# A change to a kernel

A Trainium2 kernel in Tile. Each change is traced through the code before it is run; then its result is given, and at the end why.

## The inputs

From the reference program:

~~~python
kernel_name = 'mk_gnn_resnorm_d2_gnn_r8_4a3870'
~~~

The reference program's inputs, by name, type and shape:

~~~text
x: float32 [12500, 64]
src: int32 [200000]
dst: int32 [200000]
edge_attr_32: float32 [200000, 32]
edge_type_8: int32 [200000]
L0_gnn_u: float32 [16, 32]
L0_gnn_W1: float32 [192, 64]
L0_gnn_b1: float32 [64]
L0_gnn_W2: float32 [160, 64]
L0_gnn_b2: float32 [64]
L1_gnn_fc_weight: float32 [8, 64, 64]
L1_gnn_attn_weight: float32 [8, 128, 1]
~~~

## The kernel

This version passes the check below.

~~~python
from contextlib import ExitStack
import concourse.bass as bass
import concourse.tile as tile
from concourse import mybir
from concourse._compat import with_exitstack
from concourse.bass import ds
from concourse.masks import make_identity
F32 = mybir.dt.float32
BF16 = mybir.dt.bfloat16
I32 = mybir.dt.int32
AF = mybir.ActivationFunctionType
OP = mybir.AluOpType
AX = mybir.AxisListType
ENG = mybir.EngineType
PSUM = bass.MemoryType.PSUM
N, E, D, DE, NR = 12500, 200000, 64, 32, 8
P = 125
EC = 128
NT = N // P
KS = 4
RE = KS * EC
S = 2
K = S * KS
RQ = 4
NCE = -(-E // EC)
NRE = -(-NCE // KS)
NRUN = -(-NRE // RQ) * RQ
NC = NRUN * KS
NG = -(-NRE // S)
W = 96
NWIN = (N + W - 1) // W
LATE = 1
NS = NG + LATE
NQ1 = 4
Q = 3 * NR + 1
C = D + 1
EPS = 1e-5
@with_exitstack
def gnn_kernel(ctx: ExitStack, tc, x, xT, src, dstp, dst, et, eaT, u, W1, b1, W2, b2, fc, aw, out):
    nc = tc.nc
    consts = ctx.enter_context(tc.tile_pool(name="consts", bufs=1))
    keep = ctx.enter_context(tc.tile_pool(name="keep", bufs=1))
    dram = ctx.enter_context(tc.tile_pool(name="dram", bufs=1, space=bass.MemoryType.DRAM))
    fixed = ctx.enter_context(tc.tile_pool(name="fixed", bufs=1, space=PSUM))
    a_tab = dram.tile([N + W, D], F32, name="a_tab")
    b_tab = dram.tile([N, D], F32, name="b_tab")
    z_tab = dram.tile([N * NR, D + 1], F32, name="z_tab")
    d_tab = dram.tile([N + W, Q], BF16, name="d_tab")
    x1_tab = dram.tile([N, D], F32, name="x1_tab")
    bases = dram.tile([3, NRUN], F32, name="bases")
    rel_tab = dram.tile([NRUN, RE], BF16, name="rel_tab")
    ident = consts.tile([128, 128], F32, name="ident")
    make_identity(nc, ident)
    none = consts.tile([P, 1], F32, name="none")
    nc.vector.memset(none, 0.0)
    eps = consts.tile([P, 1], F32, name="eps")
    nc.vector.memset(eps, EPS)
    iota = consts.tile([128, 128], F32, name="iota")
    nc.gpsimd.iota(iota, pattern=[[1, 128]], base=0, channel_multiplier=0,
                   allow_small_or_imprecise_dtypes=True)
    iota_p = consts.tile([128, 1], F32, name="iota_p")
    nc.gpsimd.iota(iota_p, pattern=[[0, 1]], base=0, channel_multiplier=1,
                   allow_small_or_imprecise_dtypes=True)
    minus_p = consts.tile([128, 1], F32, name="minus_p")
    nc.vector.tensor_scalar_mul(minus_p, iota_p, -1.0)
    steps = consts.tile([128, NWIN], F32, name="steps")
    nc.gpsimd.iota(steps, pattern=[[W, NWIN]], base=0, channel_multiplier=0,
                   allow_small_or_imprecise_dtypes=True)
    firsts = consts.tile([P, NT], F32, name="firsts")
    nc.gpsimd.iota(firsts, pattern=[[P, NT]], base=0, channel_multiplier=0,
                   allow_small_or_imprecise_dtypes=True)
    paces = consts.tile([1, NS], F32, name="paces")
    nc.gpsimd.iota(paces, pattern=[[P, NS]], base=0, channel_multiplier=0,
                   allow_small_or_imprecise_dtypes=True)
    ones_row = consts.tile([1, W], BF16, name="ones_row")
    nc.vector.memset(ones_row, 1.0)
    psc = fixed.tile([128, 512], F32, name="psc")
    nc.vector.tensor_copy(psc[:, :128], iota)
    iota_n, iota_r = psc[:EC, :W], psc[:EC, :NR]
    w1x = consts.tile([D, 2, D], F32, name="w1x")
    nc.sync.dma_start(w1x, W1[0:2 * D, :].rearrange("(s i) o -> i s o", s=2))
    w1u = consts.tile([DE, D], F32, name="w1u")
    nc.sync.dma_start(w1u, W1[2 * D + DE:, :])
    w2x = consts.tile([2 * D, D], F32, name="w2x")
    nc.sync.dma_start(w2x, W2[0:2 * D, :])
    w2u = consts.tile([DE, D], F32, name="w2u")
    nc.sync.dma_start(w2u, W2[2 * D:, :])
    u0 = consts.tile([DE, 1], F32, name="u0")
    nc.sync.dma_start(u0, u[0:1, :].rearrange("o c -> c o"))
    c1 = consts.tile([P, D], F32, name="c1")
    nc.sync.dma_start(c1, b1.partition_broadcast(P))
    c2 = consts.tile([P, D], F32, name="c2")
    nc.sync.dma_start(c2, b2.partition_broadcast(P))
    fcw = consts.tile([D, NR, D], F32, name="fcw")
    nc.scalar.dma_start(fcw, fc.rearrange("r i o -> i r o"))
    wsd = consts.tile([D, 2, NR], F32, name="wsd")
    src_i = keep.tile([EC, NC], I32, name="src_i")
    nc.scalar.dma_start(src_i, src)
    et_i = keep.tile([EC, NC], I32, name="et_i")
    nc.scalar.dma_start(et_i, et)
    dst_i = keep.tile([EC, NC], I32, name="dst_i")
    nc.scalar.dma_start(dst_i, dstp)
    rel = keep.tile([EC, NC], F32, name="rel")
    base_b = keep.tile([EC, NRUN], F32, name="base_b")
    row_i = keep.tile([EC, NC], I32, name="row_i")
    nc.vector.scalar_tensor_tensor(row_i, src_i, float(NR), et_i, OP.mult, OP.add)
    base_row = keep.tile([1, NRUN], I32, name="base_row")
    count_row = keep.tile([1, NRUN], I32, name="count_row")
    runs_more = keep.tile([1, 1], I32, name="runs_more")
    slot_row = keep.tile([1, NS + 1], I32, name="slot_row")
    dqs = []
    for j in range(2):
        t = keep.tile([P, Q], BF16, name=f"dq{j}")
        nc.vector.memset(t[:, 3 * NR:], 1.0)
        dqs.append(t)
    nodes = ctx.enter_context(ExitStack())
    npool = nodes.enter_context(tc.tile_pool(name="nodes", bufs=1))
    xa = npool.tile([2 * D, N + W], F32, name="xa")
    nc.gpsimd.memset(xa[D:, :], 0.0)
    for j in range(4):
        s = slice(j * (N // 4), (j + 1) * (N // 4))
        nc.sync.dma_start(xa[:D, s], xT[:, s])
    aws = []
    for j in range(4):
        t = npool.tile([128, S, D], F32, name=f"aw{j}")
        for s in range(S):
            nc.scalar.dma_start(t[W:, s, :], W1[2 * D:2 * D + DE, :])
        aws.append(t)
    with (
        tc.tile_pool(name="pre", bufs=1) as pre,
        tc.tile_pool(name="pre2", bufs=2) as pre2,
        tc.tile_pool(name="pre_ps", bufs=2, space=PSUM) as pps,
    ):
        for c, wu in ((c1, w1u), (c2, w2u)):
            ps = pps.tile([P, 4, 2 * D], F32, tag="ab", name="ps_c")
            nc.tensor.matmul(ps[:, 0, :D], u0.to_broadcast([DE, P]), wu, start=True, stop=True)
            nc.vector.tensor_add(c, c, ps[:, 0, :D])
        for j in range(NT // 4):
            ps = pps.tile([P, 4, 2 * D], F32, tag="ab", name="ps_ab")
            for i in range(4):
                t = j * 4 + i
                nc.tensor.matmul(ps[:, i, :], xa[:D, t * P:(t + 1) * P], w1x, start=True, stop=True)
            a_s = pre2.tile([P, 4, D], F32, name="a_s", bufs=4)
            b_s = pre2.tile([P, 4, D], F32, name="b_s", bufs=4)
            nc.scalar.copy(b_s, ps[:, :, D:])
            nc.vector.tensor_add(a_s, ps[:, :, :D], c1[:, None, :].to_broadcast([P, 4, D]))
            rows = slice(j * 4 * P, (j + 1) * 4 * P)
            nc.sync.dma_start(b_tab[rows, :].rearrange("(i p) d -> p i d", p=P), b_s)
            nc.scalar.dma_start(a_tab[rows, :].rearrange("(i p) d -> p i d", p=P), a_s)
        zero = pre.tile([W, D], F32, name="zero")
        nc.vector.memset(zero, 0.0)
        nc.scalar.dma_start(a_tab[N:, :], zero)
        zero_q = pre.tile([W, Q], BF16, name="zero_q")
        nc.vector.memset(zero_q, 0.0)
        nc.scalar.dma_start(d_tab[N:, :], zero_q)
        NQ = NRUN // RQ
        dg = pre.tile([NQ, RQ, RE], I32, name="dg")
        nc.sync.dma_start(dg, dst.rearrange("(q r) e -> q r e", r=RQ))
        low = pre.tile([NQ, RQ], F32, name="low")
        nc.vector.tensor_reduce(low, dg, AX.X, OP.min)
        nc.sync.dma_start(bases[0].rearrange("(q r) -> q r", r=RQ), low)
        dr = pre.tile([NQ, RQ, RE], BF16, name="dr")
        nc.vector.tensor_sub(dr, dg, low.unsqueeze(2).to_broadcast([NQ, RQ, RE]))
        nc.sync.dma_start(rel_tab.rearrange("(q r) e -> q r e", r=RQ), dr)
        high = pre.tile([NQ, RQ], F32, name="high")
        nc.vector.tensor_reduce(high, dg, AX.X, OP.max)
        nc.vector.tensor_sub(high, high, low)
        past = pre.tile([NQ, RQ, NWIN], F32, name="past")
        nc.vector.tensor_tensor(past, steps[:NQ, None, :].to_broadcast([NQ, RQ, NWIN]),
                                high.unsqueeze(2).to_broadcast([NQ, RQ, NWIN]), OP.is_le)
        count = pre.tile([NQ, RQ], F32, name="count")
        nc.vector.tensor_reduce(count, past, AX.X, OP.add)
        nc.sync.dma_start(bases[1].rearrange("(q r) -> q r", r=RQ), count)
        begun = pre.tile([NQ, RQ, NT], F32, name="begun")
        nc.vector.tensor_tensor(begun, firsts[:NQ, None, :].to_broadcast([NQ, RQ, NT]),
                                low.unsqueeze(2).to_broadcast([NQ, RQ, NT]), OP.is_le)
        at = pre.tile([NQ, RQ], F32, name="at")
        nc.vector.tensor_reduce(at, begun, AX.X, OP.add)
        nc.vector.tensor_scalar(at, at, -1.0, float(P), OP.add, OP.mult)
        nc.sync.dma_start(bases[2].rearrange("(q r) -> q r", r=RQ), at)
        both = pre.tile([1, 3, NRUN], F32, name="both")
        nc.sync.dma_start(both, bases.rearrange("(o s) r -> o s r", o=1))
        nc.vector.tensor_copy(base_row, both[:, 0, :])
        nc.vector.tensor_copy(count_row, both[:, 1, :])
        more = pre.tile([1, 1], F32, name="more")
        nc.vector.tensor_reduce(more, both[:, 1, :], AX.X, OP.max)
        one = pre.tile([1, 1], F32, name="one")
        nc.vector.tensor_scalar(one, more, 1.5, None, OP.is_lt)
        nc.vector.tensor_scalar(more, more, 1.5, float(NRUN), OP.is_ge, OP.mult)
        nc.vector.tensor_copy(runs_more, more)
        lo = [pre.tile([1, 2 * NS], F32, name=f"lo{i}") for i in range(2)]
        for t in lo:
            nc.vector.memset(t, float(N))
        nc.vector.tensor_reduce(lo[0][:, :NG - 1], both[:, 2, S:].rearrange("o (g s) -> o g s", s=S), AX.X, OP.min)
        step = 1
        while step < NS:
            nc.vector.tensor_tensor(lo[1][:, :NS], lo[0][:, :NS], lo[0][:, step:step + NS], OP.min)
            lo.reverse()
            step *= 2
        up = [pre.tile([1, 2 * NS], F32, name=f"up{i}") for i in range(2)]
        for t in up:
            nc.vector.memset(t, float(P))
        nc.vector.scalar_tensor_tensor(up[0][:, NS:], lo[0][:, :NS], one, paces, OP.mult, OP.subtract)
        step = 1
        while step < NS:
            nc.vector.tensor_tensor(up[1][:, NS:], up[0][:, NS:], up[0][:, NS - step:2 * NS - step], OP.min)
            up.reverse()
            step *= 2
        done = pre.tile([1, NS], F32, name="done")
        nc.vector.scalar_tensor_tensor(done, up[0][:, NS:], float(P), paces, OP.min, OP.add)
        nc.vector.tensor_copy(slot_row[:, NS:], done[:, NS - 1:])
        nc.vector.tensor_scalar(slot_row[:, :NS], done, -float(P), 0.0, OP.add, OP.max)
        nc.sync.dma_start(base_b, bases[0].partition_broadcast(EC))
        nc.vector.tensor_sub(
            rel.rearrange("p (r k) -> p r k", k=KS), dst_i.rearrange("p (r k) -> p r k", k=KS),
            base_b.unsqueeze(2).to_broadcast([EC, NRUN, KS]))
        for s in range(2):
            awb = pre2.tile([D, NR, D], F32, name="awb")
            nc.scalar.dma_start(awb, aw[:, s * D:(s + 1) * D].partition_broadcast(D))
            nc.vector.tensor_mul(awb, awb, fcw)
            nc.vector.tensor_reduce(wsd[:, s, :], awb, AX.X, OP.add)
    def window_of(row, at, *engines):
        return nc.values_load(row[0:1, at], engines=engines, min_val=0, max_val=N - 1,
                              skip_runtime_bounds_check_because="a destination, so a node")
    def each_window(body):
        last = nc.values_load(runs_more[0:1, 0:1], min_val=0, max_val=NRUN)
        with tc.For_i(0, last) as r:
            n = nc.values_load(count_row[0:1, ds(r, 1)], min_val=1, max_val=NWIN)
            with tc.For_i(1, n) as w:
                body(r, w)
    def spread(psum, row, n):
        ps = psum.tile([W, n, 512], F32, name="ps_row")
        for s in range(n):
            nc.tensor.matmul(ps[:, s, :RE], ones_row, row[:, s, :], start=True, stop=True)
        return ps[:, :, :RE]
    def choose(work, rel_of, n):
        oh = work.tile([EC, n * KS, W], F32, name="oh")
        nc.vector.tensor_tensor(oh, iota_n[:, None, :].to_broadcast([EC, n * KS, W]),
                                rel_of.unsqueeze(2).to_broadcast([EC, n * KS, W]), OP.is_equal)
        return oh
    def gather(to, table, idx, chunks):
        for k in range(chunks):
            nc.gpsimd.indirect_dma_start(
                out=to[:, k, :], out_offset=None, in_=table[:, :],
                in_offset=bass.IndirectOffsetOnAxis(ap=idx[:, k:k + 1], axis=0))
        if chunks < to.shape[1]:
            nc.gpsimd.memset(to[:, chunks:, :], 0.0)
    def further(work, r, w):
        chunks = ds(r * KS, KS)
        idx = work.tile([EC, KS], I32, name="x_idx")
        nc.vector.tensor_copy(idx, src_i[:, chunks])
        rl = work.tile([EC, KS], F32, name="x_rel")
        nc.vector.tensor_scalar(rl, dst_i[:, chunks], base_b[:, ds(r, 1)], None, OP.subtract)
        nc.vector.tensor_scalar(rl, rl, steps[:, ds(w, 1)], None, OP.subtract)
        row_i = work.tile([1, RE], I32, name="x_row_i")
        nc.sync.dma_start(row_i, dst[ds(r, 1), :])
        nc.vector.tensor_scalar(row_i, row_i, base_b[0:1, ds(r, 1)], None, OP.subtract)
        row = work.tile([1, 1, RE], BF16, name="x_row")
        nc.vector.tensor_scalar(row[:, 0, :], row_i, steps[0:1, ds(w, 1)], None, OP.subtract)
        base = nc.s_assert_within(
            window_of(base_row, ds(r, 1), ENG.DVE, ENG.SP) + w * W, 0, N - 1,
            skip_runtime_bounds_check_because="the window holds a destination of the run")
        return idx, rl, row, base
    def sum0(work, psum, n, chunks, idx, rel_of, row_of, ea_of, wins_of, aw_t):
        row = row_of()
        cb = work.tile([128, n, RE], F32, name="cb", bufs=4)
        nc.sync.dma_start(cb[W:, :, :], ea_of.rearrange("r c e -> c r e"))
        for s, b in enumerate(wins_of(ENG.SP)):
            nc.sync.dma_start(aw_t[:W, s, :], a_tab[ds(b, W), :])
        bg = work.tile([EC, n * KS, D], F32, name="bg", bufs=4)
        gather(bg, b_tab, idx, chunks)
        yield
        ps_row = spread(psum, row, n)
        yield
        nc.vector.tensor_scalar(cb[:W, :, :], ps_row, iota_p[:W], None, OP.is_equal)
        yield
        pm = psum.tile([EC, n * KS, D], F32, name="pm")
        for k in range(n * KS):
            s, i = divmod(k, KS)
            nc.tensor.matmul(pm[:, k, :], cb[:, s, i * EC:(i + 1) * EC], aw_t[:, s, :], start=True, stop=True)
        oh = choose(work, rel_of, n)
        yield
        msg = work.tile([EC, n * KS, D], F32, name="msg")
        nc.vector.tensor_add(msg, pm, bg)
        nc.scalar.activation(msg, msg, AF.Relu)
        yield
        pa = psum.tile([128, n, W], F32, name="pa")
        for k in range(n * KS):
            s, i = divmod(k, KS)
            nc.tensor.matmul(pa[D:, s, :], msg[:, k, :], oh[:, k, :], start=(i == 0), stop=(i == KS - 1))
        yield
        wins = wins_of(ENG.DVE)
        yield
        for s, b in enumerate(wins):
            mine = xa[D:, ds(b, W)]
            nc.vector.tensor_add(mine, mine, pa[D:, s, :])
    def parts(work, v, to, shape):
        rest = work.tile(shape, F32, name="rest")
        nc.vector.tensor_copy(to(0), v)
        nc.vector.tensor_sub(rest, v, to(0))
        nc.vector.tensor_copy(to(1), rest)
        nc.vector.tensor_sub(to(2), rest, to(1))
    def finish0(work, psum, n0_of, dq):
        n0 = n0_of(ENG.DVE)
        yield
        xs = work.tile([2 * D, P], F32, name="xs")
        nc.vector.tensor_copy(xs, xa[:, ds(n0, P)])
        n0 = n0_of(ENG.SP)
        xn = work.tile([P, D], F32, name="xn")
        nc.sync.dma_start(xn, x[ds(n0, P), :])
        yield
        po = psum.tile([P, D], F32, name="po")
        nc.tensor.matmul(po, xs, w2x, start=True, stop=True)
        yield
        y = work.tile([P, D], F32, name="y")
        nc.vector.tensor_add(y, po, c2)
        nc.vector.scalar_tensor_tensor(y, y, 0.0, xn, OP.max, OP.add)
        st = work.tile([P, nc.vector.BN_STATS_DIM], F32, name="ln_st")
        nc.vector.bn_stats(out=st, in_=y)
        mv = work.tile([P, nc.vector.BN_AGGR_DIM], F32, name="ln_mv")
        nc.vector.bn_aggr(out=mv, in_=st)
        v = work.tile([P, 1], F32, name="ln_v1")
        nc.scalar.activation(v, mv[:, 1:2], AF.Sqrt, bias=eps)
        yield
        nc.vector.reciprocal(v, v)
        x1 = work.tile([P, D], F32, name="x1")
        nc.vector.tensor_scalar(x1, y, mv[:, 0:1], v, OP.subtract, OP.mult)
        nc.sync.dma_start(x1_tab[ds(n0, P), :], x1)
        yield
        px = psum.tile([D, P], F32, name="px")
        nc.tensor.transpose(px, x1, ident[:P, :P])
        yield
        x1T = work.tile([D, P], F32, name="x1T")
        nc.vector.tensor_copy(x1T, px)
        yield
        pz = psum.tile([P, NR, D], F32, name="pz")
        nc.tensor.matmul(pz, x1T, fcw, start=True, stop=True)
        yield
        pw = psum.tile([P, D], F32, name="pw")
        nc.tensor.matmul(pw[:, :2 * NR], x1T, wsd.rearrange("d s r -> d (s r)"), start=True, stop=True)
        yield
        z = work.tile([P, NR, D + 1], F32, name="z")
        nc.scalar.copy(z[:, :, :D], pz)
        nc.vector.tensor_copy(z[:, :, D], pw[:, :NR])
        nc.sync.dma_start(
            z_tab[ds(n0 * NR, P * NR), :].rearrange("(p r) c -> p (r c)", r=NR),
            z.rearrange("p r c -> p (r c)"))
        parts(work, pw[:, NR:2 * NR], lambda i: dq[:, i * NR:(i + 1) * NR], [P, NR])
        nc.sync.dma_start(d_tab[ds(n0, P), :], dq)
    def slot(i):
        return lambda engine: nc.values_load(
            slot_row[0:1, i:i + 1], engines=[engine], min_val=0, max_val=N - P,
            skip_runtime_bounds_check_because="the first node of a tile")
    def span(g):
        n = min(S, NRE - g * S)
        return n, min(n * KS, NCE - g * K), slice(g * K, g * K + n * KS)
    def row_load(work, g):
        def load():
            n = span(g)[0]
            row = work.tile([1, n, RE], BF16, name="row", bufs=4)
            nc.sync.dma_start(row, rel_tab[g * S:g * S + n, :].rearrange("(o s) e -> o s e", o=1))
            return row
        return load
    def wins_load(g):
        return lambda engine: [window_of(base_row, slice(g * S + s, g * S + s + 1), engine) for s in range(span(g)[0])]
    def all_of(pieces):
        for _ in pieces:
            pass
    class Banks:
        def __init__(self, pool, tags={}, **bufs):
            self.pool, self.tags, self.bufs = pool, tags, bufs
        def tile(self, shape, dt, name):
            return self.pool.tile(shape, dt, name=name, tag=self.tags.get(name, name), bufs=self.bufs.get(name, 1))
    groups, slots = {}, {}
    def group(g):
        if 0 <= g < NG:
            next(groups[g], None)
    def node(i):
        if 0 <= i < NS:
            next(slots[i], None)
    with (
        tc.tile_pool(name="l0", bufs=2) as work,
        tc.tile_pool(name="l0_ps", bufs=1, space=PSUM) as pool,
        tc.manual_schedule(),
    ):
        psum = Banks(pool, {"po": "small", "pw": "small"})
        for i in range(-3, NS + 2):
            g = i + 3
            if g < NG:
                n, chunks, c = span(g)
                groups[g] = sum0(work, psum, n, chunks, src_i[:, c], rel[:, c], row_load(work, g),
                                 eaT[g * S:g * S + n], wins_load(g), aws[g % 4])
            if 0 <= i < NS:
                slots[i] = finish0(work, psum, slot(i), dqs[i % 2])
            group(i + 3)
            node(i - 2)
            group(i)
            node(i - 1)
            node(i - 2)
            group(i)
            group(i + 2)
            group(i)
            node(i)
            node(i - 1)
            node(i - 2)
            node(i - 1)
            group(i)
            node(i)
            node(i - 1)
            group(i + 3)
            group(i + 1)
            node(i)
    with (
        tc.tile_pool(name="r0", bufs=1) as work,
        tc.tile_pool(name="r0_ps", bufs=1, space=PSUM) as psum,
    ):
        def more0(r, w):
            idx, rl, row, base = further(work, r, w)
            all_of(sum0(work, psum, 1, KS, idx, rl, lambda: row, eaT[ds(r, 1)], lambda engine: [base], aws[0]))
        each_window(more0)
    with (
        tc.tile_pool(name="r0n", bufs=1) as work,
        tc.tile_pool(name="r0n_ps", bufs=1, space=PSUM) as psum,
    ):
        begin = nc.values_load(slot_row[0:1, NS:], min_val=0, max_val=N)
        with tc.For_i(begin, N, P) as n0:
            at = nc.s_assert_within(n0, 0, N - P, skip_runtime_bounds_check_because="the first node of a tile")
            all_of(finish0(work, psum, lambda engine: at, dqs[0]))
    nodes.close()
    late = ctx.enter_context(tc.tile_pool(name="late", bufs=1))
    acc = late.tile([C, N + W], F32, name="acc")
    top = late.tile([C, N + W], F32, name="top")
    for t in (acc, top):
        nc.scalar.copy(t, none[:D + 1].to_broadcast([C, N + W]))
    def sum1(work, psum, n, chunks, idx, rel_of, et_of, row_of, wins_of):
        row = row_of()
        dw = work.tile([W, n, Q], BF16, name="dw", bufs=4)
        for s, b in enumerate(wins_of(ENG.SP)):
            nc.sync.dma_start(dw[:, s, :], d_tab[ds(b, W), :])
        zg = work.tile([EC, n * KS, C], F32, name="zg", bufs=4)
        gather(zg, z_tab, idx, chunks)
        yield
        off = work.tile([W, n, RE], BF16, name="off")
        for s in range(S):
            if s < n:
                ps_row = psum.tile([W, 512], F32, name="ps_row")
                nc.tensor.matmul(ps_row[:, :RE], ones_row, row[:, s, :], start=True, stop=True)
                nc.scalar.activation(off[:, s, :], ps_row[:, :RE], AF.Abs, bias=minus_p[:W])
            yield
        ohT = work.tile([W, n, RE], BF16, name="ohT", bufs=3)
        nc.scalar.activation(ohT, off, AF.Relu, bias=1.0, scale=-1.0)
        yield
        oh = choose(work, rel_of, n)
        yield
        pq = psum.tile([EC, n * KS, Q + 4], F32, name="pq")
        for k in range(n * KS):
            s, i = divmod(k, KS)
            nc.tensor.matmul(pq[:, k, :Q], ohT[:, s, i * EC:(i + 1) * EC], dw[:, s, :], start=True, stop=True)
        yield
        er = work.tile([EC, n * KS, NR], F32, name="er")
        nc.vector.tensor_tensor(er, iota_r[:, None, :].to_broadcast([EC, n * KS, NR]),
                                et_of.unsqueeze(2).to_broadcast([EC, n * KS, NR]), OP.is_equal)
        ed = work.tile([EC, n * KS, 3, NR], F32, name="ed")
        nc.vector.tensor_tensor(ed, pq[:, :, :3 * NR].rearrange("p k (j r) -> p k j r", j=3),
                                er.unsqueeze(2).to_broadcast([EC, n * KS, 3, NR]), OP.mult)
        e = work.tile([EC, n * KS], F32, name="e")
        nc.vector.tensor_reduce(e, ed.rearrange("p k j r -> p k (j r)"), AX.X, OP.add)
        yield
        nc.vector.tensor_add(e, e, zg[:, :, D])
        nc.vector.scalar_tensor_tensor(e, e, 0.0, pq[:, :, 3 * NR], OP.max, OP.mult)
        pt = psum.tile([128, n * (W + EC)], F32, name="pt")
        tp = pt[:EC, :n * W].rearrange("p (s w) -> p s w", s=n)
        tt = pt[:W, n * W:].rearrange("p (s e) -> p s e", s=n)
        t = work.tile([EC, n, W], F32, name="t")
        for i in range(KS):
            for s in range(n):
                k = s * KS + i
                to = t if i == KS - 1 else tp
                if i == 0:
                    nc.vector.tensor_scalar(to[:, s, :], oh[:, k, :], e[:, k:k + 1], None, OP.mult)
                else:
                    nc.vector.scalar_tensor_tensor(to[:, s, :], oh[:, k, :], e[:, k:k + 1], tp[:, s, :],
                                                   OP.mult, OP.max)
        for s in range(n):
            nc.tensor.transpose(tt[:, s, :], t[:, s, :], ident[:EC, :EC])
        yield
        m = work.tile([W, n], F32, name="m")
        nc.vector.tensor_reduce(m, tt, AX.X, OP.max)
        mq = work.tile([W, n, 3], BF16, name="mq")
        parts(work, m, lambda i: mq[:, :, i], [W, n])
        yield
        for k in range(n * KS):
            s, i = divmod(k, KS)
            nc.tensor.matmul(pq[:, k, Q:Q + 3], ohT[:, s, i * EC:(i + 1) * EC], mq[:, s, :], start=True, stop=True)
        yield
        em = work.tile([EC, n * KS], F32, name="em")
        nc.vector.tensor_reduce(em, pq[:, :, Q:Q + 3], AX.X, OP.add)
        nc.vector.tensor_sub(e, e, em)
        wz = work.tile([EC, n * KS, C], F32, name="wz")
        nc.scalar.activation(pq[:, :, Q + 3], e, AF.Exp)
        nc.scalar.activation(wz[:, :, D], e, AF.Exp)
        yield
        nc.vector.tensor_mul(wz[:, :, :D], zg[:, :, :D], pq[:, :, Q + 3:].to_broadcast([EC, n * KS, D]))
        yield
        pb = psum.tile([C, n, 512], F32, name="pb")[:, :, :4 * W].rearrange("c s (j w) -> c s j w", j=4)
        ph = pb[:, :, 3, :]
        for s in range(n):
            nc.tensor.matmul(pb[:, s, 0, :], m[:, s:s + 1].to_broadcast([W, C]), ident[:W, :W],
                             start=True, stop=True)
        for k in range(n * KS):
            s, i = divmod(k, KS)
            nc.tensor.matmul(ph[:, s, :], wz[:, k, :], oh[:, k, :], start=(i == 0), stop=(i == KS - 1))
        yield
        wins = wins_of(ENG.DVE)
        yield
        d = work.tile([C, n, W], F32, name="d")
        for s, b in enumerate(wins):
            most = top[:, ds(b, W)]
            nc.vector.tensor_sub(d[:, s, :], most, pb[:, s, 0, :])
            nc.vector.tensor_max(most, most, pb[:, s, 0, :])
        r = work.tile([C, 2, n, W], F32, name="r")
        fe = work.tile([C, n, W], F32, name="fe")
        nc.scalar.activation(r[:, 0, :, :], d, AF.Relu)
        nc.scalar.activation(fe, r[:, 0, :, :], AF.Exp, scale=-1.0)
        nc.scalar.activation(r[:, 1, :, :], d, AF.Relu, scale=-1.0)
        nc.scalar.activation(pb[:, :, 1, :], r[:, 1, :, :], AF.Exp, scale=-1.0)
        yield
        for s, b in enumerate(wins):
            mine = acc[:, ds(b, W)]
            nc.vector.tensor_mul(pb[:, s, 2, :], ph[:, s, :], fe[:, s, :])
            nc.vector.tensor_mul(mine, mine, pb[:, s, 1, :])
            nc.vector.tensor_add(mine, mine, pb[:, s, 2, :])
    def finish1(work, psum, n0_of, y, mv):
        n0 = n0_of(ENG.DVE)
        yield
        own = work.tile([C, P], F32, name="own")
        nc.vector.tensor_copy(own, acc[:, ds(n0, P)])
        n0 = n0_of(ENG.SP)
        xn = work.tile([P, D], F32, name="xn1")
        nc.sync.dma_start(xn, x1_tab[ds(n0, P), :])
        yield
        pl = psum.tile([P, C], F32, name="pl")
        nc.tensor.transpose(pl, own, ident[:C, :C])
        yield
        den = work.tile([P, 1], F32, name="den")
        nc.vector.tensor_scalar_max(den, pl[:, D:], 1e-30)
        nc.vector.reciprocal(den, den)
        nc.vector.scalar_tensor_tensor(y, pl[:, :D], den, xn, OP.mult, OP.add)
        st = work.tile([P, nc.vector.BN_STATS_DIM], F32, name="ln_st")
        nc.vector.bn_stats(out=st, in_=y)
        nc.vector.bn_aggr(out=mv, in_=st)
    def scale1(work, n0s_of, y, mv):
        n = len(n0s_of)
        v = work.tile([P, n], F32, name="ln_v")
        nc.scalar.activation(v, mv[:, :n, 1], AF.Sqrt, bias=eps)
        again = work.tile([1, 1], F32, name="again")
        nc.scalar.activation(again, none[:1], AF.Exp)
        nc.vector.reciprocal(v, v)
        for j, n0_of in enumerate(n0s_of):
            nc.vector.tensor_scalar(y[:, j, :], y[:, j, :], mv[:, j, 0:1], v[:, j:j + 1], OP.subtract, OP.mult)
            nc.sync.dma_start(out[ds(n0_of(ENG.SP), P), :], y[:, j, :])
    with (
        tc.tile_pool(name="l1", bufs=2) as work,
        tc.tile_pool(name="l1_ps", bufs=1, space=PSUM) as pool,
        tc.manual_schedule(),
    ):
        psum = Banks(pool, pq=2)
        groups, slots, ys = {}, {}, {}
        for i in range(-3, NS + 2):
            g = i + 3
            if g < NG:
                n, chunks, c = span(g)
                groups[g] = sum1(work, psum, n, chunks, row_i[:, c], rel[:, c], et_i[:, c],
                                 row_load(work, g), wins_load(g))
            j = i - 1
            if 0 <= j < NS:
                if j % NQ1 == 0:
                    ys[j // NQ1] = (work.tile([P, NQ1, D], F32, name="y1"),
                                    work.tile([P, NQ1, nc.vector.BN_AGGR_DIM], F32, name="ln_mv"))
                y, mv = ys[j // NQ1]
                slots[j] = finish1(work, psum, slot(j), y[:, j % NQ1, :], mv[:, j % NQ1, :])
            group(i + 3)
            group(i + 2)
            group(i)
            group(i + 2)
            group(i + 2)
            group(i + 1)
            group(i - 1)
            node(i - 1)
            group(i)
            group(i)
            group(i + 1)
            group(i - 1)
            group(i)
            node(i - 2)
            group(i - 1)
            node(i - 1)
            group(i)
            group(i)
            group(i + 1)
            node(i - 1)
            j = i - 2
            if 0 <= j < NS and (j % NQ1 == NQ1 - 1 or j == NS - 1):
                scale1(work, [slot(q) for q in range(j - j % NQ1, j + 1)], *ys[j // NQ1])
    with (
        tc.tile_pool(name="r1", bufs=1) as work,
        tc.tile_pool(name="r1_ps", bufs=1, space=PSUM) as psum,
    ):
        def more1(r, w):
            idx, rl, row, base = further(work, r, w)
            chunks = ds(r * KS, KS)
            etx = work.tile([EC, KS], I32, name="x_et")
            nc.vector.tensor_copy(etx, et_i[:, chunks])
            nc.vector.tensor_copy(idx, row_i[:, chunks])
            all_of(sum1(work, psum, 1, KS, idx, rl, etx, lambda: row, lambda engine: [base]))
        each_window(more1)
    with (
        tc.tile_pool(name="r1n", bufs=1) as work,
        tc.tile_pool(name="r1n_ps", bufs=1, space=PSUM) as psum,
    ):
        begin = nc.values_load(slot_row[0:1, NS:], min_val=0, max_val=N)
        with tc.For_i(begin, N, P) as n0:
            at = nc.s_assert_within(n0, 0, N - P, skip_runtime_bounds_check_because="the first node of a tile")
            y = work.tile([P, 1, D], F32, name="y1")
            mv = work.tile([P, 1, nc.vector.BN_AGGR_DIM], F32, name="ln_mv")
            all_of(finish1(work, psum, lambda engine: at, y[:, 0, :], mv[:, 0, :]))
            scale1(work, [lambda engine: at], y, mv)
def kernel(x, src, dst, edge_attr_32, edge_type_8, L0_gnn_u, L0_gnn_W1, L0_gnn_b1, L0_gnn_W2,
           L0_gnn_b2, L1_gnn_fc_weight, L1_gnn_attn_weight):
    import numpy as np
    import concourse.bacc as bacc
    from concourse.bass_utils import run_bass_kernel_spmd
    x, src, dst, ea, et = (np.asarray(a) for a in (x, src, dst, edge_attr_32, edge_type_8))
    more = NC * EC - E
    srcp, etp, dstp, dstr = (np.pad(a, (0, more), mode="edge") for a in (src, et, dst, dst))
    dstp[E:] = 1 << 20
    by_chunk = [a.reshape(NC, EC).T for a in (srcp, dstp, etp)]
    eap = np.pad(ea, ((0, more), (0, 0)))
    given = {
        "x": x,
        "xT": x.T,
        "src": by_chunk[0],
        "dstp": by_chunk[1],
        "dst": dstr.reshape(NRUN, RE),
        "et": by_chunk[2],
        "eaT": eap.reshape(NRUN, RE, DE).transpose(0, 2, 1),
        "u": L0_gnn_u,
        "W1": L0_gnn_W1,
        "b1": L0_gnn_b1,
        "W2": L0_gnn_W2,
        "b2": L0_gnn_b2,
        "fc": L1_gnn_fc_weight,
        "aw": np.asarray(L1_gnn_attn_weight)[:, :, 0],
    }
    nc = bacc.Bacc("TRN2", target_bir_lowering=False, num_devices=1)
    arrays, args = {}, []
    for name, a in given.items():
        a = np.ascontiguousarray(a)
        arrays[f"in_{name}"] = a
        args.append(nc.dram_tensor(f"in_{name}", a.shape, mybir.dt.from_np(a.dtype), kind="ExternalInput").ap())
    args.append(nc.dram_tensor("out", (N, D), F32, kind="ExternalOutput").ap())
    with tile.TileContext(nc) as tc:
        gnn_kernel(tc, *args)
    r = run_bass_kernel_spmd(nc, [arrays], core_ids=[0])
    return r.results[0]["out"]
~~~

## The check

Each version is built for the chip and then run in the instruction-level simulator with its race detector on. The run must end, and the outputs must be finite and agree with the reference within bounds. A version can fail by a data race, a semaphore race, a deadlock, NaN or inf, wrong values, a read of memory that it has not written, or a refusal by the build. The simulator fills memory that was never written with NaN and refuses most reads of bytes that still belong to an earlier tile. Tile gives a tile its slot at its first write; tiles of one tag take their slots in the order in which the code first writes them, while other ready work may be reordered; a deadlock over slots is found when the kernel is built.

## Change 1, to the kernel above

~~~diff
--- before.py
+++ after.py
@@ -29,8 +29,10 @@
 NG = -(-NRE // S)
 W = 96
 NWIN = (N + W - 1) // W
+FIRST = 90
 LATE = 1
 NS = NG + LATE
+NSL = NS - FIRST
 NQ1 = 4
 Q = 3 * NR + 1
 C = D + 1
@@ -69,9 +71,11 @@
     firsts = consts.tile([P, NT], F32, name="firsts")
     nc.gpsimd.iota(firsts, pattern=[[P, NT]], base=0, channel_multiplier=0,
                    allow_small_or_imprecise_dtypes=True)
-    paces = consts.tile([1, NS], F32, name="paces")
-    nc.gpsimd.iota(paces, pattern=[[P, NS]], base=0, channel_multiplier=0,
+    paces = consts.tile([1, NSL], F32, name="paces")
+    nc.gpsimd.iota(paces, pattern=[[P, NSL]], base=0, channel_multiplier=0,
                    allow_small_or_imprecise_dtypes=True)
+    one_f = consts.tile([1, 1], F32, name="one_f")
+    nc.vector.memset(one_f, 1.0)
     ones_row = consts.tile([1, W], BF16, name="ones_row")
     nc.vector.memset(ones_row, 1.0)
     psc = fixed.tile([128, 512], F32, name="psc")
@@ -107,7 +111,7 @@
     base_row = keep.tile([1, NRUN], I32, name="base_row")
     count_row = keep.tile([1, NRUN], I32, name="count_row")
     runs_more = keep.tile([1, 1], I32, name="runs_more")
-    slot_row = keep.tile([1, NS + 1], I32, name="slot_row")
+    slot_row = keep.tile([1, NSL + 1], I32, name="slot_row")
     dqs = []
     for j in range(2):
         t = keep.tile([P, Q], BF16, name=f"dq{j}")
@@ -197,19 +201,19 @@
             nc.vector.tensor_tensor(lo[1][:, :NS], lo[0][:, :NS], lo[0][:, step:step + NS], OP.min)
             lo.reverse()
             step *= 2
-        up = [pre.tile([1, 2 * NS], F32, name=f"up{i}") for i in range(2)]
+        up = [pre.tile([1, 2 * NSL], F32, name=f"up{i}") for i in range(2)]
         for t in up:
             nc.vector.memset(t, float(P))
-        nc.vector.scalar_tensor_tensor(up[0][:, NS:], lo[0][:, :NS], one, paces, OP.mult, OP.subtract)
+        nc.vector.scalar_tensor_tensor(up[0][:, NSL:], lo[0][:, FIRST:NS], one, paces, OP.mult, OP.subtract)
         step = 1
-        while step < NS:
-            nc.vector.tensor_tensor(up[1][:, NS:], up[0][:, NS:], up[0][:, NS - step:2 * NS - step], OP.min)
+        while step < NSL:
+            nc.vector.tensor_tensor(up[1][:, NSL:], up[0][:, NSL:], up[0][:, NSL - step:2 * NSL - step], OP.min)
             up.reverse()
             step *= 2
-        done = pre.tile([1, NS], F32, name="done")
-        nc.vector.scalar_tensor_tensor(done, up[0][:, NS:], float(P), paces, OP.min, OP.add)
-        nc.vector.tensor_copy(slot_row[:, NS:], done[:, NS - 1:])
-        nc.vector.tensor_scalar(slot_row[:, :NS], done, -float(P), 0.0, OP.add, OP.max)
+        done = pre.tile([1, NSL], F32, name="done")
+        nc.vector.scalar_tensor_tensor(done, up[0][:, NSL:], float(P), paces, OP.min, OP.add)
+        nc.vector.tensor_copy(slot_row[:, NSL:], done[:, NSL - 1:])
+        nc.vector.tensor_scalar(slot_row[:, :NSL], done, -float(P), 0.0, OP.add, OP.max)
         nc.sync.dma_start(base_b, bases[0].partition_broadcast(EC))
         nc.vector.tensor_sub(
             rel.rearrange("p (r k) -> p r k", k=KS), dst_i.rearrange("p (r k) -> p r k", k=KS),
@@ -233,8 +237,8 @@
         for s in range(n):
             nc.tensor.matmul(ps[:, s, :RE], ones_row, row[:, s, :], start=True, stop=True)
         return ps[:, :, :RE]
-    def choose(work, rel_of, n):
-        oh = work.tile([EC, n * KS, W], F32, name="oh")
+    def choose(work, rel_of, n, bufs=2):
+        oh = work.tile([EC, n * KS, W], F32, name="oh", bufs=bufs)
         nc.vector.tensor_tensor(oh, iota_n[:, None, :].to_broadcast([EC, n * KS, W]),
                                 rel_of.unsqueeze(2).to_broadcast([EC, n * KS, W]), OP.is_equal)
         return oh
@@ -258,7 +262,7 @@
         row = work.tile([1, 1, RE], BF16, name="x_row")
         nc.vector.tensor_scalar(row[:, 0, :], row_i, steps[0:1, ds(w, 1)], None, OP.subtract)
         base = nc.s_assert_within(
-            window_of(base_row, ds(r, 1), ENG.DVE, ENG.SP) + w * W, 0, N - 1,
+            window_of(base_row, ds(r, 1), ENG.DVE, ENG.SP, ENG.Activation) + w * W, 0, N - 1,
             skip_runtime_bounds_check_because="the window holds a destination of the run")
         return idx, rl, row, base
     def sum0(work, psum, n, chunks, idx, rel_of, row_of, ea_of, wins_of, aw_t):
@@ -349,7 +353,7 @@
         nc.sync.dma_start(d_tab[ds(n0, P), :], dq)
     def slot(i):
         return lambda engine: nc.values_load(
-            slot_row[0:1, i:i + 1], engines=[engine], min_val=0, max_val=N - P,
+            slot_row[0:1, i - FIRST:i - FIRST + 1], engines=[engine], min_val=0, max_val=N - P,
             skip_runtime_bounds_check_because="the first node of a tile")
     def span(g):
         n = min(S, NRE - g * S)
@@ -376,7 +380,7 @@
         if 0 <= g < NG:
             next(groups[g], None)
     def node(i):
-        if 0 <= i < NS:
+        if i in slots:
             next(slots[i], None)
     with (
         tc.tile_pool(name="l0", bufs=2) as work,
@@ -390,7 +394,7 @@
                 n, chunks, c = span(g)
                 groups[g] = sum0(work, psum, n, chunks, src_i[:, c], rel[:, c], row_load(work, g),
                                  eaT[g * S:g * S + n], wins_load(g), aws[g % 4])
-            if 0 <= i < NS:
+            if FIRST <= i < NS:
                 slots[i] = finish0(work, psum, slot(i), dqs[i % 2])
             group(i + 3)
             node(i - 2)
@@ -422,7 +426,7 @@
         tc.tile_pool(name="r0n", bufs=1) as work,
         tc.tile_pool(name="r0n_ps", bufs=1, space=PSUM) as psum,
     ):
-        begin = nc.values_load(slot_row[0:1, NS:], min_val=0, max_val=N)
+        begin = nc.values_load(slot_row[0:1, NSL:], min_val=0, max_val=N)
         with tc.For_i(begin, N, P) as n0:
             at = nc.s_assert_within(n0, 0, N - P, skip_runtime_bounds_check_because="the first node of a tile")
             all_of(finish0(work, psum, lambda engine: at, dqs[0]))
@@ -437,7 +441,7 @@
         dw = work.tile([W, n, Q], BF16, name="dw", bufs=4)
         for s, b in enumerate(wins_of(ENG.SP)):
             nc.sync.dma_start(dw[:, s, :], d_tab[ds(b, W), :])
-        zg = work.tile([EC, n * KS, C], F32, name="zg", bufs=4)
+        zg = work.tile([EC, n * KS, C], F32, name="zg", bufs=5)
         gather(zg, z_tab, idx, chunks)
         yield
         off = work.tile([W, n, RE], BF16, name="off")
@@ -447,12 +451,13 @@
                 nc.tensor.matmul(ps_row[:, :RE], ones_row, row[:, s, :], start=True, stop=True)
                 nc.scalar.activation(off[:, s, :], ps_row[:, :RE], AF.Abs, bias=minus_p[:W])
             yield
-        ohT = work.tile([W, n, RE], BF16, name="ohT", bufs=3)
+        ohT = work.tile([W, n, RE], BF16, name="ohT", bufs=4)
         nc.scalar.activation(ohT, off, AF.Relu, bias=1.0, scale=-1.0)
         yield
-        oh = choose(work, rel_of, n)
+        oh = choose(work, rel_of, n, bufs=3)
         yield
         pq = psum.tile([EC, n * KS, Q + 4], F32, name="pq")
+        score = pq[:, :, Q + 3]
         for k in range(n * KS):
             s, i = divmod(k, KS)
             nc.tensor.matmul(pq[:, k, :Q], ohT[:, s, i * EC:(i + 1) * EC], dw[:, s, :], start=True, stop=True)
@@ -467,27 +472,39 @@
         nc.vector.tensor_reduce(e, ed.rearrange("p k j r -> p k (j r)"), AX.X, OP.add)
         yield
         nc.vector.tensor_add(e, e, zg[:, :, D])
-        nc.vector.scalar_tensor_tensor(e, e, 0.0, pq[:, :, 3 * NR], OP.max, OP.mult)
-        pt = psum.tile([128, n * (W + EC)], F32, name="pt")
-        tp = pt[:EC, :n * W].rearrange("p (s w) -> p s w", s=n)
-        tt = pt[:W, n * W:].rearrange("p (s e) -> p s e", s=n)
+        nc.vector.scalar_tensor_tensor(score, e, 0.0, pq[:, :, 3 * NR], OP.max, OP.mult)
+        pt = psum.tile([128, n * (EC + W + 1)], F32, name="pt")
+        tt = pt[:W, :n * EC].rearrange("p (s e) -> p s e", s=n)
+        rows = pt[:C, n * EC:n * (EC + W)].rearrange("p (s w) -> p s w", s=n)
+        column = pt[:W, n * (EC + W):]
+        oe = work.tile([EC, n * KS, W], F32, name="oe")
+        nc.vector.tensor_mul(oe, oh, score.unsqueeze(2).to_broadcast([EC, n * KS, W]))
         t = work.tile([EC, n, W], F32, name="t")
-        for i in range(KS):
-            for s in range(n):
-                k = s * KS + i
-                to = t if i == KS - 1 else tp
-                if i == 0:
-                    nc.vector.tensor_scalar(to[:, s, :], oh[:, k, :], e[:, k:k + 1], None, OP.mult)
-                else:
-                    nc.vector.scalar_tensor_tensor(to[:, s, :], oh[:, k, :], e[:, k:k + 1], tp[:, s, :],
-                                                   OP.mult, OP.max)
+        nc.vector.tensor_reduce(t, oe.rearrange("p (s i) w -> p s w i", s=n), AX.X, OP.max)
         for s in range(n):
             nc.tensor.transpose(tt[:, s, :], t[:, s, :], ident[:EC, :EC])
         yield
+        wins, wins_a = wins_of(ENG.DVE), wins_of(ENG.Activation)
+        yield
         m = work.tile([W, n], F32, name="m")
         nc.vector.tensor_reduce(m, tt, AX.X, OP.max)
+        for s in range(n):
+            nc.tensor.matmul(rows[:, s, :], m[:, s:s + 1].to_broadcast([W, C]), ident[:W, :W],
+                             start=True, stop=True)
+        yield
+        most = work.tile([C, n, W], F32, name="most")
+        d = work.tile([C, n, W], F32, name="d")
+        for s in range(S):
+            if s < n:
+                nc.vector.tensor_max(most[:, s, :], top[:, ds(wins[s], W)], rows[:, s, :])
+                nc.vector.tensor_sub(d[:, s, :], top[:, ds(wins[s], W)], most[:, s, :])
+                nc.scalar.copy(top[:, ds(wins_a[s], W)], most[:, s, :])
+            yield
+        for s in range(n):
+            nc.tensor.matmul(column[:, s:s + 1], most[0:1, s, :], one_f, start=True, stop=True)
+        yield
         mq = work.tile([W, n, 3], BF16, name="mq")
-        parts(work, m, lambda i: mq[:, :, i], [W, n])
+        parts(work, column, lambda i: mq[:, :, i], [W, n])
         yield
         for k in range(n * KS):
             s, i = divmod(k, KS)
@@ -495,46 +512,26 @@
         yield
         em = work.tile([EC, n * KS], F32, name="em")
         nc.vector.tensor_reduce(em, pq[:, :, Q:Q + 3], AX.X, OP.add)
-        nc.vector.tensor_sub(e, e, em)
+        nc.vector.tensor_sub(e, score, em)
         wz = work.tile([EC, n * KS, C], F32, name="wz")
-        nc.scalar.activation(pq[:, :, Q + 3], e, AF.Exp)
         nc.scalar.activation(wz[:, :, D], e, AF.Exp)
-        yield
-        nc.vector.tensor_mul(wz[:, :, :D], zg[:, :, :D], pq[:, :, Q + 3:].to_broadcast([EC, n * KS, D]))
-        yield
-        pb = psum.tile([C, n, 512], F32, name="pb")[:, :, :4 * W].rearrange("c s (j w) -> c s j w", j=4)
-        ph = pb[:, :, 3, :]
-        for s in range(n):
-            nc.tensor.matmul(pb[:, s, 0, :], m[:, s:s + 1].to_broadcast([W, C]), ident[:W, :W],
-                             start=True, stop=True)
+        for k in range(n * KS):
+            nc.scalar.activation(wz[:, k, :D], zg[:, k, :D], AF.Copy, scale=wz[:, k, D:])
+        pb = psum.tile([C, 2, n, W], F32, name="pb")
+        nc.scalar.activation(pb[:, 0, :, :], d, AF.Exp)
+        yield
         for k in range(n * KS):
             s, i = divmod(k, KS)
-            nc.tensor.matmul(ph[:, s, :], wz[:, k, :], oh[:, k, :], start=(i == 0), stop=(i == KS - 1))
-        yield
-        wins = wins_of(ENG.DVE)
-        yield
-        d = work.tile([C, n, W], F32, name="d")
-        for s, b in enumerate(wins):
-            most = top[:, ds(b, W)]
-            nc.vector.tensor_sub(d[:, s, :], most, pb[:, s, 0, :])
-            nc.vector.tensor_max(most, most, pb[:, s, 0, :])
-        r = work.tile([C, 2, n, W], F32, name="r")
-        fe = work.tile([C, n, W], F32, name="fe")
-        nc.scalar.activation(r[:, 0, :, :], d, AF.Relu)
-        nc.scalar.activation(fe, r[:, 0, :, :], AF.Exp, scale=-1.0)
-        nc.scalar.activation(r[:, 1, :, :], d, AF.Relu, scale=-1.0)
-        nc.scalar.activation(pb[:, :, 1, :], r[:, 1, :, :], AF.Exp, scale=-1.0)
+            nc.tensor.matmul(pb[:, 1, s, :], wz[:, k, :], oh[:, k, :], start=(i == 0), stop=(i == KS - 1))
         yield
         for s, b in enumerate(wins):
             mine = acc[:, ds(b, W)]
-            nc.vector.tensor_mul(pb[:, s, 2, :], ph[:, s, :], fe[:, s, :])
-            nc.vector.tensor_mul(mine, mine, pb[:, s, 1, :])
-            nc.vector.tensor_add(mine, mine, pb[:, s, 2, :])
+            nc.vector.tensor_mul(mine, mine, pb[:, 0, s, :])
+            nc.vector.tensor_add(mine, mine, pb[:, 1, s, :])
     def finish1(work, psum, n0_of, y, mv):
-        n0 = n0_of(ENG.DVE)
-        yield
+        n0 = n0_of(ENG.Activation)
         own = work.tile([C, P], F32, name="own")
-        nc.vector.tensor_copy(own, acc[:, ds(n0, P)])
+        nc.scalar.copy(own, acc[:, ds(n0, P)])
         n0 = n0_of(ENG.SP)
         xn = work.tile([P, D], F32, name="xn1")
         nc.sync.dma_start(xn, x1_tab[ds(n0, P), :])
@@ -556,52 +553,59 @@
         again = work.tile([1, 1], F32, name="again")
         nc.scalar.activation(again, none[:1], AF.Exp)
         nc.vector.reciprocal(v, v)
+        shift = work.tile([P, n], F32, name="ln_shift")
+        nc.vector.scalar_tensor_tensor(shift, mv[:, :n, 0], -1.0, v, OP.mult, OP.mult)
+        yield
         for j, n0_of in enumerate(n0s_of):
-            nc.vector.tensor_scalar(y[:, j, :], y[:, j, :], mv[:, j, 0:1], v[:, j:j + 1], OP.subtract, OP.mult)
+            nc.scalar.activation(y[:, j, :], y[:, j, :], AF.Identity, bias=shift[:, j:j + 1], scale=v[:, j:j + 1])
             nc.sync.dma_start(out[ds(n0_of(ENG.SP), P), :], y[:, j, :])
     with (
         tc.tile_pool(name="l1", bufs=2) as work,
         tc.tile_pool(name="l1_ps", bufs=1, space=PSUM) as pool,
         tc.manual_schedule(),
     ):
-        psum = Banks(pool, pq=2)
-        groups, slots, ys = {}, {}, {}
-        for i in range(-3, NS + 2):
+        psum = Banks(pool, pq=2, pb=2)
+        groups, slots, ys, scales = {}, {}, {}, {}
+        for i in range(-3, NS + 4):
             g = i + 3
             if g < NG:
                 n, chunks, c = span(g)
                 groups[g] = sum1(work, psum, n, chunks, row_i[:, c], rel[:, c], et_i[:, c],
                                  row_load(work, g), wins_load(g))
-            j = i - 1
-            if 0 <= j < NS:
-                if j % NQ1 == 0:
-                    ys[j // NQ1] = (work.tile([P, NQ1, D], F32, name="y1"),
-                                    work.tile([P, NQ1, nc.vector.BN_AGGR_DIM], F32, name="ln_mv"))
-                y, mv = ys[j // NQ1]
-                slots[j] = finish1(work, psum, slot(j), y[:, j % NQ1, :], mv[:, j % NQ1, :])
+            q, at = divmod(i - 2 - FIRST, NQ1)
+            if FIRST <= i - 2 < NS:
+                if at == 0:
+                    ys[q] = (work.tile([P, NQ1, D], F32, name="y1"),
+                             work.tile([P, NQ1, nc.vector.BN_AGGR_DIM], F32, name="ln_mv"))
+                y, mv = ys[q]
+                slots[i - 2] = finish1(work, psum, slot(i - 2), y[:, at, :], mv[:, at, :])
             group(i + 3)
+            group(i - 1)
+            group(i - 1)
             group(i + 2)
             group(i)
-            group(i + 2)
+            group(i)
+            group(i - 1)
+            for q in scales:
+                next(scales[q], None)
             group(i + 2)
             group(i + 1)
+            group(i)
+            group(i)
+            group(i)
             group(i - 1)
-            node(i - 1)
-            group(i)
-            group(i)
+            group(i - 2)
+            group(i)
+            group(i)
+            group(i + 2)
             group(i + 1)
-            group(i - 1)
-            group(i)
             node(i - 2)
-            group(i - 1)
-            node(i - 1)
-            group(i)
-            group(i)
-            group(i + 1)
-            node(i - 1)
-            j = i - 2
-            if 0 <= j < NS and (j % NQ1 == NQ1 - 1 or j == NS - 1):
-                scale1(work, [slot(q) for q in range(j - j % NQ1, j + 1)], *ys[j // NQ1])
+            node(i - 3)
+            node(i - 2)
+            q, at = divmod(i - 3 - FIRST, NQ1)
+            if FIRST <= i - 3 < NS and (at == NQ1 - 1 or i - 3 == NS - 1):
+                scales = {q: scale1(work, [slot(j) for j in range(i - 3 - at, i - 2)], *ys[q])}
+                next(scales[q])
     with (
         tc.tile_pool(name="r1", bufs=1) as work,
         tc.tile_pool(name="r1_ps", bufs=1, space=PSUM) as psum,
@@ -618,13 +622,13 @@
         tc.tile_pool(name="r1n", bufs=1) as work,
         tc.tile_pool(name="r1n_ps", bufs=1, space=PSUM) as psum,
     ):
-        begin = nc.values_load(slot_row[0:1, NS:], min_val=0, max_val=N)
+        begin = nc.values_load(slot_row[0:1, NSL:], min_val=0, max_val=N)
         with tc.For_i(begin, N, P) as n0:
             at = nc.s_assert_within(n0, 0, N - P, skip_runtime_bounds_check_because="the first node of a tile")
             y = work.tile([P, 1, D], F32, name="y1")
             mv = work.tile([P, 1, nc.vector.BN_AGGR_DIM], F32, name="ln_mv")
             all_of(finish1(work, psum, lambda engine: at, y[:, 0, :], mv[:, 0, :]))
-            scale1(work, [lambda engine: at], y, mv)
+            all_of(scale1(work, [lambda engine: at], y, mv))
 def kernel(x, src, dst, edge_attr_32, edge_type_8, L0_gnn_u, L0_gnn_W1, L0_gnn_b1, L0_gnn_W2,
            L0_gnn_b2, L1_gnn_fc_weight, L1_gnn_attn_weight):
     import numpy as np
~~~

### Trace

1. The hunks in order.
   - Constants: `FIRST = 90`, `NSL = NS - FIRST`.
   - `paces`, `slot_row`, `up` and `done` shrink to NSL; `one_f` [1,1] is new.
   - `choose` takes `bufs`; `further` also loads its base for Activation.
   - `slot(i)` indexes `i - FIRST`; `node` tests `i in slots`; layer 0 makes slots only from FIRST.
   - `sum1`: `zg` 5, `ohT` 4, `oh` 3 buffers. The score lives in `pq[:, :, Q + 3]`, `oe` replaces the max chain, and `pt` is re-cut into `tt`, `rows`, `column`. `top` is updated early by ScalarE, the shift is the running maximum `most`, and `pb` becomes [C,2,n,W].
   - `finish1`: `own` copied by ScalarE, one yield fewer. `scale1` becomes a generator using an Identity activation.
   - The layer 1 call order is new, with `pb=2`; the tail loops use NSL and `all_of(scale1(...))`.

2. Numbers: NCE=1563, NRE=391, NRUN=392, NG=196, NS=197, NSL=107, NT=100.

3. Slot table. `up[0][:, NSL:]` takes `lo[0][:, FIRST:NS]`, 107 wide, against `paces` of 107. The prefix minimum runs steps 1 to 64; the lowest index read is NSL-64=43, in the half memset to P. So done[k] is the minimum of P(k+1) and of lo[90+j]+P(k-j) over j≤k.
   - k=0: done ≤ 125, slot 0.
   - k=106: lo[195] and lo[196] both hold N from the memset, and done ≤ lo[196] = 12500, so slot ≤ N-P.
   - If `done` stalls, a tile is repeated; finishing it writes only its own output rows, so repeating is harmless. Nodes left over go to the loop starting at `slot_row[0:1, NSL:]`.
   - With `one`=0, done is 0 everywhere, slots clamp to 0 and the tail does everything.

4. Are all indices of `slot` in range? Layer 0 has i in 90..196, giving 0..106. Layer 1 uses i-2 under `FIRST <= i - 2 < NS`. `scale1` ranges over i-3-at..i-3, where `at` is counted from FIRST. All are in range. The layer 0 call order is otherwise untouched, and `node` on a missing key does nothing.

5. Pieces of the new `sum1`, separated by yields: 1 loads; 2 and 3 `off`; 4 `ohT`; 5 `oh`; 6 `pq`; 7 `e`; 8 score, `t`, transposes; 9 registers; 10 `m`, `rows`; 11 and 12 `most`, `top`; 13 `column`; 14 `mq`; 15 `pq` at Q:Q+3; 16 `wz` and `pb[:, 0]`; 17 `pb[:, 1]`; 18 `acc`. That makes eighteen.
   Calls for group g: 1 in trip g-3; 3 in g-2; 2 in g-1; 7 in g (pieces 7–13); 4 in g+1 (14–17); 1 in g+2 (18). The sum is 18, so no piece is dropped. Group 195 ends in trip 197; the loop runs to 200.

6. Does any tag need a slot that a later line releases? Trip i, in code order:
   - `zg`, 5: group i+3 needs the slot of i-2, whose piece 16 ran in trip i-1.
   - `ohT`, 4: i+2 needs i-2, whose piece 15 ran in trip i-1.
   - `oh`, 3: i+1 needs i-2, whose piece 17 ran in trip i-1.
   - `pq`, 2: i+1 at its second call needs i-1, whose piece 16 is the third `group(i - 1)`, earlier in the trip.
   - `pt`, 1: group i writes it in piece 8 (second `group(i)`); group i-1 last reads `column` in piece 14, the first `group(i - 1)`, which comes before.
   - `pb`, 2: group i-1 needs i-3, whose piece 18 ran in trip i-1.
   - `e` and `d`, 2: group i needs i-2, finished with both in trip i-1.
   - `dw`, 4: at most three live.
   Every release precedes its reuse in code order, so there is no cycle.

7. Layer 1 nodes. Slot i-2 starts after `group(i - 2)` gave piece 18, so `acc` holds groups up to i-2, as lo[i-2] requires. The order `node(i - 2)`, `node(i - 3)`, `node(i - 2)` reads `pl` of slot i-3 before slot i-2 transposes into it. `own` and `xn1` have two buffers with at most two live. The last slot 196 makes its third step in trip 199; its `scale1` starts there and ends in trip 200.

8. PSUM banks in layer 1: `psc` 1, `pq` 928 B ×2, `ps_row` 1, `pt` 450×4=1800 B 1, `pb` 384×4=1536 B ×2, `pl` 1. The total is 8, exactly the memory.

9. SBUF per partition, padded to 32 B. Constants 6720; keep 36672; `acc` and `top` 100800. Layer 1: row 8192, dw 512, zg 10400, off 4096, ohT 8192, oh 9216, er 512, ed 1536, oe 6144, t 1536, most 1536, d 1536, wz 4160, own 1024, xn1 512, y1 2048, small tiles about 700, together about 61850. The total is about 206050 against about 212,800. It fits, with roughly 6.6 KiB free.

10. Does a `start=True` matmul destroy the score in `pq`? Piece 15 writes columns Q:Q+3 of the bank holding the score in Q+3. The Trainium skill's PSUM page says the first-matmul flag clears bits, not data, so the later `tensor_sub(e, score, em)` still sees it. The same answers `pb[:, 0]` written by ScalarE before the matmuls into `pb[:, 1]`. There s=0 completes its four matmuls before s=1 starts, so no open sum loses its bits. In `pt` every matmul is single.

11. Operand legality. Each new VectorE operation has at most one PSUM tensor input: `oh` with `score`, `top` with `rows`, `score` with `em`, `mine` with `pb`. PSUM writes are fp32. `top - most` has two SBUF inputs, both starting at partition 0. `column` has lhsT [1,96] and rhs [1,1], both at partition 0, output [96,1]. `AF.Copy` with `scale=wz[:, k, D:]` is a per-partition pointer, which the ScalarE page allows; `wz[:, k, D]` was written by the Exp just before on the same engine, and the wait for it is Tile's.

12. Is the running maximum still right where the two windows of a group overlap? s=0 computes most0 and copies it into `top`; s=1 then reads the updated `top`, giving d1 = most0 - most1. In piece 18 `acc` is multiplied by exp(d0) and gains messages relative to most0, then by exp(d1) and gains those relative to most1. That is consistent. Group g+1 touches `top` one trip after group g, and `acc` is updated in the same order. Scores are ≥0 and `top` starts at 0, so rows without edges keep d=0. d ≤ 0, so exp cannot overflow.

13. Does `column` carry the right row? All rows of `rows` are copies of `m` transposed, and all channels of `top` start equal and are updated equally, so `most[0:1]` is the maximum. `parts` then splits it into three bf16 parts.

14. Who moves `top` between engines? VectorE reads it with `wins`, ScalarE writes it with `wins_a`; both registers come from the same `base_row` entry. Dependencies through dynamic slices are Tile's. `wins` now stays live from piece 9 to piece 18: three groups, six VectorE values. The Trainium skill does not give a register count; six is modest. In the `r1` pass the base is now also loaded for Activation, which covers `wins_of(ENG.Activation)`.

15. n=1 (group 195 and the `r1` pass): `pt` is 225 wide, `column` one wide, and the `range(S)` loop yields twice regardless, so the piece count holds. In `scale1`, -mean·v + y·v equals the old (y-mean)·v within rounding; `shift` is written before the yield.

16. Weighing: no fault survived. The riskiest new access is ScalarE's write `nc.scalar.copy(top[:, ds(wins_a[s], W)], most[:, s, :])` between VectorE reads; the in-order `for s in range(S)` loop and one trip per group close it. Remaining doubt lies in builder rules for the Copy activation with a pointer scale and in register pressure. The forecast is a pass.

Verdict before the run: it passes the check (chance of passing: 85 in 100).

### Result

The version passed the check. It also gave the right result on a Trainium2 chip.

## Why change 1 passed

A near version deadlocked:

~~~text
DeadlockException: Deadlock detected!
Tile dw_20044 (needed by I-20051, InstDMACopy from kernel.py::443) is waiting for a slot of tag 'dw' (without tag= or offset=, a tile's tag is its name) of pool 'l1' (bufs=4); all of that tag's slots are held by dw_19555, dw_19650, dw_19776, dw_19910.
Tile oh_19839 (needed by I-19840, InstTensorTensor from kernel.py::242) is waiting for a slot of tag 'oh' (without tag= or offset=, a tile's tag is its name) of pool 'l1' (bufs=3); all of that tag's slots are held by oh_19540, oh_19602, oh_19713.
[cut]
~~~

From that version to this one:

~~~diff
--- before.py
+++ after.py
@@ -585,4 +585,5 @@
             group(i + 2)
             group(i)
+            group(i)
             group(i - 1)
             for q in scales:
~~~

The place that could break most easily is the call order in layer 1. `sum1` now has eighteen pieces. The calls give one group 1 (`group(i + 3)`) + 3 + 2 + 7 (`group(i)`) + 4 (`group(i - 1)`) + 1 (`group(i - 2)`) = 18. So the last reader of `oh`, the matmuls into `pb[:, 1, s, :]` (piece 17), falls in the last `group(i - 1)`, one trip before group i+1 reuses that slot in `choose(work, rel_of, n, bufs=3)`.

The near version lacks one `group(i)`, leaving 17 calls. Group i-2 then reaches piece 17 only in `group(i - 2)`, which stands after the `group(i + 1)` call that first writes the fourth `oh`. The message says this: oh_19839 waits while all three slots are held by oh_19540, oh_19602 and oh_19713. By the call order these are likely group 3 waiting on groups 0, 1 and 2. The `dw` line follows: dw_19555 is likely group 3's, and its reader, piece 6, stands after the blocked `oh`. The cycle likely closes through the engine queues: group i's transposes (piece 8) stand before that piece 17 on TensorE and need `t`, which VectorE computes after the blocked `oh`; the message is cut. The added `group(i)` moves piece 17 back a trip. The rule comes from the code and the message.

The trace in hindsight. The forecast was right. Steps 5 and 6 decided it: eighteen pieces against eighteen calls, and "whose piece 17 ran in trip i-1" for `oh`, exactly the release that the near version loses. Recounted: the PSUM sum (1+2+1+1+2+1 = 8 banks), the SBUF sum (6720 + 36672 + 100800 + about 61850, near 206050) and the slot table all hold. Step 14 rested on a guess about registers ("six is modest"); the passing build settles it. The pass also settles the open doubt on the Copy activation with a pointer scale, and the chip run agrees on the values.

To carry over. When a hand-ordered generator pipeline changes its number of pieces, count the pieces against the calls per group, then check for each tag that the last reader stands, in call order, before the first write that reuses its slot.
